# A change to a kernel

A Trainium2 kernel in Tile for eight cores. Each change is traced through the code before it is run; then its result is given, and at the end why.

## The inputs

From the reference program:

~~~python
kernel_name = 'mk_xattn_ffn_d1_seqx_r8_c86f24'
~~~

The reference program's inputs, by name, type and shape, before any split over the cores:

~~~text
x: bfloat16 [16, 128, 256]
ctx_1024: bfloat16 [16, 128, 128]
fside_BxSx2_0: bfloat16 [16, 128, 2]
L0_xattn_Wq: bfloat16 [256, 256]
L0_xattn_Wkv: bfloat16 [128, 512]
L0_xattn_Wout: bfloat16 [256, 256]
L0_xattn_bout: bfloat16 [256]
L0_ffn_gate_w: bfloat16 [256, 8]
L0_ffn_gate_b: bfloat16 [8]
L0_ffn_w1: bfloat16 [8, 256, 1024]
L0_ffn_b1: bfloat16 [8, 1024]
L0_ffn_w2: bfloat16 [8, 1024, 256]
L0_ffn_b2: bfloat16 [8, 256]
~~~

## The kernel

This version passes the check below.

~~~python
import numpy as np
import ml_dtypes
import concourse.bass as bass
import concourse.tile as tile
from concourse import mybir
from concourse.libnrt import PhysicalAddress, get_dma_mask_from_physical
from concourse.replica_groups import logical_to_physical_core_id
BF = mybir.dt.bfloat16
F32 = mybir.dt.float32
I32 = mybir.dt.int32
I16 = mybir.dt.int16
U32 = mybir.dt.uint32
ACTF = mybir.ActivationFunctionType
ALU = mybir.AluOpType
ENG = mybir.EngineType
ALL = ("core_a", "core_b", "hbm")
T = 256
OFF = 256
SCALE = float(1.0 / np.sqrt(8.0))
SAFE = 60.0
BOUT = 8
def input_shard_spec():
    return {
        "x": (ALL, None, None),
        "ctx_1024": (ALL, None, None),
        "fside_BxSx2_0": (ALL, None, None),
    }
def _constants():
    p = np.arange(128)
    ident = np.eye(128)
    before = (p[:, None] < p[None, :]).astype(np.float64) - OFF * ident
    hsel = (p[:, None] // 8 == np.arange(-48, 64)[None, :]).astype(np.float64)
    headmask = ((p[:, None] % 32) // 8 == np.arange(4)[None, :]).astype(np.float64)
    cb = np.concatenate([ident, before, hsel, headmask], axis=1).astype(ml_dtypes.bfloat16)
    expand = np.zeros((16, 2, 2, 128))
    for c in range(2):
        for b in range(2):
            for d in range(128):
                pf = (d % 8) // 2
                sign = 1.0 if c == 0 or d % 2 == 1 else -1.0
                expand[c * 8 + b * 4 + pf, c, b, d] = sign
    expand = expand.reshape(16, 512).astype(ml_dtypes.bfloat16)
    turn = np.zeros((2, 2, 4, 2))
    turn[0, :, :, 0] = 1.0 / (2 * np.pi)
    turn[0, :, :, 1] = 0.01 / (2 * np.pi)
    turn[1, 0] = 0.25
    cf = np.concatenate([turn.reshape(-1), np.arange(8), [-0.5, -0.5]])
    cf = np.broadcast_to(cf, (128, cf.size)).astype(np.float32)
    cf = np.ascontiguousarray(cf).view(ml_dtypes.bfloat16)
    return np.ascontiguousarray(np.concatenate([cf, cb], axis=1)), expand
def kernel(tc, ins, outs):
    nc = tc.nc
    out = outs[0]
    cb_np, ex_np = _constants()
    cb_d = nc.inline_tensor(cb_np, name="const_bf")
    ex_d = nc.inline_tensor(ex_np, name="const_ex")
    mm = nc.tensor.matmul
    V, S, P, G = nc.vector, nc.scalar, nc.tensor, nc.gpsimd
    with (
        tc.sbuf_pool(name="sb", bufs=1) as sb,
        tc.sbuf_pool(name="wk", bufs=2) as wk,
        tc.psum_pool(name="pb", bufs=2) as pbig,
        tc.psum_pool(name="pq", bufs=2) as pq,
        tc.psum_pool(name="pm0", bufs=1) as pm0,
        tc.psum_pool(name="pm1", bufs=1) as pm1,
        tc.manual_schedule(engines={ENG.PE, ENG.Activation, ENG.DVE, ENG.Pool, ENG.SP}),
    ):
        def m0(shape, name, dtype=F32):
            return pm0.tile(shape, dtype, name=name, tag="m0")
        def big(shape, name, dtype=F32):
            return pbig.tile(shape, dtype, name=name, tag="big")
        def m1(shape, name, dtype=F32):
            return pm1.tile(shape, dtype, name=name, tag="m1")
        warm_t = sb.tile([128, 512], BF, name="warm_t")
        V.memset(warm_t[:], 0.0)
        x = sb.tile([128, 2, 256], BF, name="x")
        nc.sync.dma_start(out=x[:], in_=ins["x"].rearrange("b p d -> p b d"))
        pos = sb.tile([128, 4], BF, name="pos")
        nc.sync.dma_start(out=pos[:].rearrange("p (b q) -> p b q", b=2),
                          in_=ins["fside_BxSx2_0"].rearrange("b p d -> p b d"))
        cb = sb.tile([128, 84 + 372], BF, name="cb")
        nc.sync.dma_start(out=cb[:], in_=cb_d[:, :])
        wq = sb.tile([128, 2, 256], BF, name="wq")
        nc.sync.dma_start(out=wq[:], in_=ins["L0_xattn_Wq"].rearrange("(c p) n -> p c n", p=128))
        wkv = sb.tile([128, 512], BF, name="wkv")
        nc.sync.dma_start(out=wkv[:], in_=ins["L0_xattn_Wkv"][:, :])
        ctx = sb.tile([128, 2, 128], BF, name="ctx")
        nc.sync.dma_start(out=ctx[:], in_=ins["ctx_1024"].rearrange("b p d -> p b d"))
        ex = sb.tile([16, 2, 2, 128], BF, name="ex")
        nc.sync.dma_start(out=ex[:].rearrange("p a b d -> p (a b d)"), in_=ex_d[:, :])
        wo = sb.tile([128, 2, 256], BF, name="wo")
        nc.sync.dma_start(out=wo[:], in_=ins["L0_xattn_Wout"].rearrange("(c p) n -> p c n", p=128))
        ones = sb.tile([128, 128], BF, name="ones")
        G.memset(ones[:], 1.0)
        onesf = sb.tile([64, 1], F32, name="onesf")
        G.memset(onesf[:], 1.0)
        b1 = sb.tile([128, 128], BF, name="b1")
        G.memset(b1[:], 0.0)
        b2 = sb.tile([128, 256], BF, name="b2")
        G.memset(b2[:], 0.0)
        vaug = sb.tile([128, 2, 32, 9], BF, name="vaug")
        V.memset(vaug[:, :, :, 8:9], 1.0)
        gw = sb.tile([128, 2, 8], BF, name="gw")
        gb = sb.tile([128, 8], BF, name="gb")
        boc = sb.tile([128, 2], BF, name="boc")
        G.dma_start(out=gw[:], in_=ins["L0_ffn_gate_w"].rearrange("(c p) n -> p c n", p=128))
        G.dma_start(out=boc[:], in_=ins["L0_xattn_bout"].rearrange("(c p) -> p c", p=128))
        G.dma_start(out=gb[:], in_=ins["L0_ffn_gate_b"][:].unsqueeze(0).to_broadcast([128, 8]))
        G.dma_start(out=b2[BOUT:BOUT + 1, :], in_=ins["L0_xattn_bout"][:].unsqueeze(0))
        nc.sync.dma_start(out=b1[0:64, :], in_=ins["L0_ffn_b1"].rearrange("e (c f) -> (e c) f", f=128))
        nc.sync.dma_start(out=b2[0:8, :], in_=ins["L0_ffn_b2"][:, :])
        w1 = sb.tile([128, 8, 2, 1024], BF, name="w1")
        w2 = sb.tile([128, 8, 8, 256], BF, name="w2")
        for e in range(8):
            nc.sync.dma_start(out=w1[:, e], in_=ins["L0_ffn_w1"][e].rearrange("(c p) f -> p c f", p=128))
            nc.sync.dma_start(out=w2[:, e], in_=ins["L0_ffn_w2"][e].rearrange("(c p) d -> p c d", p=128))
        turn_m = cb[:, 0:32].bitcast(F32)
        turn_a = cb[:, 32:64].bitcast(F32)
        iota8 = cb[:, 64:80].bitcast(F32)
        mhalf = cb[:, 80:84].bitcast(F32)
        ident = cb[:, 84:212]
        before = cb[:, 212:340]
        hsel = cb[:, 340:452]
        hmask = cb[:, 452:456]
        def warm(n, alloc):
            w_p = alloc([128, 512], "w_p")
            for _ in range(n):
                mm(w_p[:], lhsT=warm_t[:, 0:128], rhs=warm_t[:], start=True, stop=True)
        junk = sb.tile([128, 4], F32, name="junk")
        S.activation(out=junk[:, 0:1], in_=warm_t[:, 0:1], func=ACTF.Sin)
        warm(6, m0)
        st = sb.tile([128, 2, 6], F32, name="st")
        mv = sb.tile([128, 2, 2], F32, name="mv")
        rstd = sb.tile([128, 2], F32, name="rstd")
        xn = sb.tile([128, 2, 256], BF, name="xn")
        for b in range(2):
            V.bn_stats(out=st[:, b], in_=x[:, b])
        for b in range(2):
            V.bn_aggr(out=mv[:, b], in_=st[:, b])
        u = sb.tile([128, 16], F32, name="u")
        ui = sb.tile([128, 16], I32, name="ui")
        V.tensor_tensor(out=u[:].rearrange("p (c q f) -> p c q f", c=2, q=4),
                        in0=pos[:].unsqueeze(1).unsqueeze(3).to_broadcast([128, 2, 4, 2]),
                        in1=turn_m.rearrange("p (c q f) -> p c q f", c=2, q=4), op=ALU.mult)
        G.tensor_scalar(out=rstd[:], in0=mv[:, :, 1], scalar1=1e-5, scalar2=None, op0=ALU.add)
        G.tensor_tensor(out=rstd[:], in0=rstd[:], in1=mhalf, op=ALU.pow)
        V.tensor_tensor(out=u[:], in0=u[:], in1=turn_a, op=ALU.add)
        V.tensor_copy(out=ui[:], in_=u[:])
        V.tensor_tensor(out=u[:], in0=u[:], in1=ui[:], op=ALU.subtract)
        V.scalar_tensor_tensor(out=u[:], in0=u[:], scalar=0.5, in1=u[:], op0=ALU.is_gt, op1=ALU.subtract)
        wqs = sb.tile([128, 2, 128, 2], BF, name="wqs")
        wks = sb.tile([128, 128, 2], BF, name="wks")
        wqv = wq[:].rearrange("p c (n t) -> p c n t", t=2)
        wkv_ = wkv[:, 0:256].rearrange("p (n t) -> p n t", t=2)
        cs = sb.tile([128, 16], BF, name="cs")
        for t in range(2):
            S.copy(out=wqs[:, :, :, t], in_=wqv[:, :, :, 1 - t])
        xT = sb.tile([128, 2, 2, 128], BF, name="xT")
        xT_p = m1([128, 4, 128], "xT_p", BF)
        for b in range(2):
            for c in range(2):
                P.transpose(xT_p[:, 2 * b + c], x[:, b, c * 128:(c + 1) * 128], ident)
        S.activation(out=cs[:], in_=u[:], func=ACTF.Sin, scale=-6.283184)
        gmid_p = m0([128, 8], "gmid_p")
        for c in range(2):
            mm(gmid_p[:], lhsT=ones[:], rhs=gw[:, c], start=c == 0, stop=c == 1)
        cm = sb.tile([128, 8], F32, name="cm")
        V.tensor_scalar(out=cm[:], in0=gmid_p[:], scalar1=1.0 / 256, scalar2=None, op0=ALU.mult)
        for t in range(2):
            G.tensor_copy(out=wks[:, :, t], in_=wkv_[:, :, 1 - t])
        hm4 = sb.tile([128, 4, 128], BF, name="hm4")
        G.tensor_copy(out=hm4[:], in_=hmask.unsqueeze(2).to_broadcast([128, 4, 128]))
        bor = sb.tile([128, 2, 128], BF, name="bor")
        G.tensor_copy(out=bor[:], in_=boc[:].unsqueeze(2).to_broadcast([128, 2, 128]))
        brow = sb.tile([128, 128], BF, name="brow")
        G.tensor_copy(out=brow[:], in_=ident[:, BOUT:BOUT + 1].to_broadcast([128, 128]))
        iota = sb.tile([128, 2 * T], I16, name="iota")
        G.iota(iota[:], pattern=[[1, 2 * T]], base=-OFF, channel_multiplier=0)
        slots = sb.tile([128, T], BF, name="slots")
        G.tensor_copy(out=slots[:], in_=iota[:, 0:T])
        wqsf = wqs[:].rearrange("p c n t -> p c (n t)")
        wksf = wks[:].rearrange("p n t -> p (n t)")
        for b in range(2):
            V.tensor_scalar(out=xn[:, b], in0=x[:, b], scalar1=mv[:, b, 0:1], scalar2=rstd[:, b:b + 1],
                            op0=ALU.subtract, op1=ALU.mult)
        gwf = sb.tile([128, 2, 8], F32, name="gwf")
        gwp = sb.tile([128, 2, 2, 8], BF, name="gwp")
        warm(2, big)
        csT_p = m0([16, 128], "csT_p", BF)
        P.transpose(csT_p[:], cs[:], ident)
        csT = sb.tile([16, 128], BF, name="csT")
        S.copy(out=csT[:], in_=csT_p[:])
        xnT = sb.tile([128, 2, 2, 128], BF, name="xnT")
        xnT_p = [pbig.tile([128, 2, 128], BF, name=f"xnT_p{b}", tag="big") for b in range(2)]
        ctxT = sb.tile([128, 2, 128], BF, name="ctxT")
        tab = sb.tile([128, 2, 2, 128], BF, name="tab")
        for c in range(2):
            P.transpose(xnT_p[0][:, c], xn[:, 0, c * 128:(c + 1) * 128], ident)
        V.tensor_copy(out=xnT[:, 0], in_=xnT_p[0][:])
        V.tensor_copy(out=xT[:].rearrange("p b c t -> p (b c t)"), in_=xT_p[:].rearrange("p a t -> p (a t)"))
        ctxT_p = m0([128, 2, 128], "ctxT_p", BF)
        for b in range(2):
            P.transpose(ctxT_p[:, b], ctx[:, b], ident)
        S.copy(out=ctxT[:], in_=ctxT_p[:])
        tab_t = pbig.tile([128, 2, 512], F32, name="tab_p", tag="big")
        tab_p = [tab_t[:, b, 0:256].rearrange("p (c t) -> p c t", c=2) for b in range(2)]
        for c in range(2):
            mm(tab_p[0][:, c], lhsT=ex[:, c, 0], rhs=csT[:], start=True, stop=True)
        S.copy(out=tab[:, :, 0], in_=tab_p[0])
        for c in range(2):
            P.transpose(xnT_p[1][:, c], xn[:, 1, c * 128:(c + 1) * 128], ident)
        V.tensor_copy(out=xnT[:, 1], in_=xnT_p[1][:])
        warm(1, m0)
        for c in range(2):
            mm(tab_p[1][:, c], lhsT=ex[:, c, 1], rhs=csT[:], start=True, stop=True)
        S.copy(out=tab[:, :, 1], in_=tab_p[1])
        S.activation(out=junk[:, 1:2], in_=warm_t[:, 0:1], func=ACTF.Exp)
        rot = [[sb.tile([128, 2, 128], BF, name=f"rot{b}{c}") for c in range(2)] for b in range(2)]
        bd = [[sb.tile([128, 4, 128], BF, name=f"bd{b}{c}") for c in range(2)] for b in range(2)]
        pt = [[sb.tile([128, 16, 128], BF, name=f"pt{b}{c}") for c in range(2)] for b in range(2)]
        sq = [[sb.tile([128, 2, 128], BF, name=f"sq{b}{c}") for c in range(2)] for b in range(2)]
        qkp = {}
        def project(b, c):
            qk_p = qkp[b, c] = pq.tile([128, 2, 2, 128], F32, name="qk_p", tag="qk")
            for s, wq_ in enumerate((wq[:], wqsf)):
                for kc in range(2):
                    mm(qk_p[:, s, 0], lhsT=wq_[:, kc, c * 128:(c + 1) * 128], rhs=xnT[:, b, kc],
                       start=kc == 0, stop=kc == 1)
            for s, wk_ in enumerate((wkv[:, 0:256], wksf)):
                mm(qk_p[:, s, 1], lhsT=wk_[:, c * 128:(c + 1) * 128], rhs=ctxT[:, b], start=True, stop=True)
        rt = {}
        def rope_mult(b, c):
            t1 = rt[b, c] = wk.tile([128, 2, 2, 128], BF, name="t1")
            V.tensor_tensor(out=t1[:], in0=qkp[b, c][:],
                            in1=tab[:, :, b].unsqueeze(2).to_broadcast([128, 2, 2, 128]), op=ALU.mult)
        def rope_add(b, c):
            t1 = rt[b, c]
            V.tensor_tensor(out=rot[b][c][:], in0=t1[:, 0], in1=t1[:, 1], op=ALU.add)
        def rope_spread(b, c):
            V.tensor_tensor(out=bd[b][c][:], in0=rot[b][c][:, 0].unsqueeze(1).to_broadcast([128, 4, 128]),
                            in1=hm4[:], op=ALU.mult)
            G.tensor_tensor(out=sq[b][c][:], in0=rot[b][c][:], in1=rot[b][c][:], op=ALU.mult)
        def scores(i):
            b, c, g2 = i // 4, i // 2 % 2, i % 2
            s_p = pbig.tile([128, 2, 512], F32, name="s_p", tag="big")
            for gg in range(2):
                g = 2 * g2 + gg
                mm(s_p[:, gg], lhsT=rot[b][c][32 * g:32 * g + 32, 1],
                   rhs=bd[b][c][32 * g:32 * g + 32].rearrange("p j t -> p (j t)"), start=True, stop=True)
            S.activation(out=pt[b][c][:, 8 * g2:8 * g2 + 8].rearrange("p h t -> p (h t)"),
                         in_=s_p[:].rearrange("p a n -> p (a n)"), func=ACTF.Exp, scale=SCALE)
        def value_projection(b):
            v_p = m1([128, 256], "v_p")
            mm(v_p[:], lhsT=ctxT[:, b], rhs=wkv[:, 256:512], start=True, stop=True)
            return v_p
        def value_copy(b, v_p):
            V.tensor_copy(out=vaug[:, b, :, 0:8], in_=v_p[:].rearrange("p (h d) -> p h d", d=8))
        project(0, 0)
        rope_mult(0, 0)
        rope_add(0, 0)
        project(0, 1)
        woT_p = m1([128, 2, 2, 128], "woT_p", BF)
        for c in range(2):
            for i in range(2):
                P.transpose(woT_p[:, c, i], wo[:, i, c * 128:(c + 1) * 128], ident)
        warm(5, m0)
        woT = sb.tile([128, 2, 256], BF, name="woT")
        S.copy(out=woT[:].rearrange("p c n -> p (c n)"), in_=woT_p[:].rearrange("p c i n -> p (c i n)"))
        V.tensor_tensor(out=gwf[:], in0=gw[:], in1=cm[:].unsqueeze(1).to_broadcast([128, 2, 8]), op=ALU.subtract)
        rope_spread(0, 0)
        V.tensor_copy(out=gwp[:, 0], in_=gwf[:])
        scores(0)
        rope_mult(0, 1)
        V.tensor_tensor(out=gwp[:, 1], in0=gwf[:], in1=gwp[:, 0], op=ALU.subtract)
        rope_add(0, 1)
        rope_spread(0, 1)
        scores(1)
        project(1, 0)
        v_p = value_projection(0)
        warm(1, m0)
        scores(2)
        scores(3)
        project(1, 1)
        rope_mult(1, 0)
        value_copy(0, v_p)
        rope_add(1, 0)
        rope_spread(1, 0)
        wgp = sb.tile([128, 2, 2, 8], BF, name="wgp")
        wg_p = m1([128, 2, 8], "wg_p")
        for i in range(2):
            k = 0
            for hl in range(2):
                for c in range(2):
                    mm(wg_p[:, i], lhsT=woT[:, c, i * 128:(i + 1) * 128], rhs=gwp[:, hl, c], start=k == 0, stop=k == 3)
                    k += 1
        scores(4)
        rope_mult(1, 1)
        V.tensor_copy(out=wgp[:, 0], in_=wg_p[:])
        scores(5)
        rope_add(1, 1)
        V.tensor_tensor(out=wgp[:, 1], in0=wg_p[:], in1=wgp[:, 0], op=ALU.subtract)
        warm(1, m0)
        x2, ap, att, aT = [], {}, {}, {}
        xn2 = [sb.tile([128, 256], BF, name=f"xn2_{b}") for b in range(2)]
        eg = [sb.tile([128, 2, 16], BF, name=f"eg{b}") for b in range(2)]
        wt = [sb.tile([128, 2], F32, name=f"wt{b}") for b in range(2)]
        dl = [sb.tile([128, 1], F32, name=f"dl{b}") for b in range(2)]
        lgs = {}
        x2s = sb.tile([128, 2, 256], F32, name="x2s")
        def values(b, c, alloc=m0):
            a_p = ap[b, c] = alloc([128, 16, 9], "a_p")
            for h in range(16):
                mm(a_p[:, h], lhsT=pt[b][c][:, h], rhs=vaug[:, b, 16 * c + h], start=True, stop=True)
        def weigh_values(b, c):
            a_p = ap[b, c]
            rec = wk.tile([128, 16], F32, name="rec")
            V.reciprocal(out=rec[:], in_=a_p[:, :, 8])
            att[b, c] = wk.tile([128, 16, 8], BF, name="att")
            V.tensor_tensor(out=att[b, c][:], in0=a_p[:, :, 0:8], in1=rec[:].unsqueeze(2).to_broadcast([128, 16, 8]),
                            op=ALU.mult)
        def turned(b, c):
            aT_p = m1([128, 128], "aT_p", BF)
            P.transpose(aT_p[:], att[b, c][:].rearrange("p h d -> p (h d)"), ident)
            aT[b, c] = wk.tile([128, 128], BF, name="aT")
            V.tensor_copy(out=aT[b, c][:], in_=aT_p[:])
        def base(b):
            x2t = pq.tile([128, 264], F32, name=f"x2_{b}", tag="qk")
            x2.append(x2t[:, 0:256])
            lgs[b] = x2t[:, 256:264]
        def base_mm(b):
            mm(x2[b], lhsT=ident, rhs=x[:, b], start=True, stop=False, skip_group_check=True)
            mm(x2[b], lhsT=brow[:], rhs=b2[:], start=False, stop=False, skip_group_check=True)
        def gate_base(b):
            for hl in range(2):
                for c in range(2):
                    for l in (xT[:, b, c], bor[:, c]):
                        mm(lgs[b], lhsT=l, rhs=gwp[:, hl, c], start=False, stop=False, skip_group_check=True)
        def project_out(b, c):
            mm(x2[b], lhsT=aT[b, c][:], rhs=wo[:, c], start=False, stop=c == 1, skip_group_check=True)
        def gate_out(b, c):
            for hl in range(2):
                mm(lgs[b], lhsT=aT[b, c][:], rhs=wgp[:, hl, c], start=False, stop=c == 1 and hl == 1,
                   skip_group_check=True)
        far, isfar = {}, sb.tile([64, 1], F32, name="isfar")
        afar = sb.tile([1, 1], I32, name="afar")
        def lengths():
            far["p"] = m0([64, 2, 256], "far_p")
            for b in range(2):
                for c in range(2):
                    i = 2 * b + c
                    mm(far["p"][:, 0], lhsT=hsel[:, 48 - 16 * i:112 - 16 * i], rhs=sq[b][c][:].rearrange("p a t -> p (a t)"),
                       start=i == 0, stop=i == 3)
        def longest():
            mx = wk.tile([64, 2], F32, name="mx")
            V.reduce_max(out=mx[:], in_=far["p"][:, 0].rearrange("p (a t) -> p a t", a=2), axis=mybir.AxisListType.X)
            V.tensor_scalar(out=isfar[:], in0=mx[:, 0:1], scalar1=mx[:, 1:2], scalar2=(SAFE / SCALE) ** 2,
                            op0=ALU.mult, op1=ALU.is_gt)
        def any_far():
            mm(far["p"][0:1, 1, 0:1], lhsT=isfar[:], rhs=onesf[:], start=True, stop=True)
        st2 = [sb.tile([128, 6], F32, name=f"st2_{b}") for b in range(2)]
        mv2 = [sb.tile([128, 2], F32, name=f"mv2_{b}") for b in range(2)]
        rs2 = [sb.tile([128, 1], F32, name=f"rs2_{b}") for b in range(2)]
        nm2 = [sb.tile([128, 1], F32, name=f"nm2_{b}") for b in range(2)]
        lg = [sb.tile([128, 8], F32, name=f"lg{b}") for b in range(2)]
        top = [sb.tile([128, 8], F32, name=f"top{b}") for b in range(2)]
        tix = [sb.tile([128, 8], U32, name=f"tix{b}") for b in range(2)]
        def norm(b):
            V.bn_stats(out=st2[b][:], in_=x2[b])
            V.bn_aggr(out=mv2[b][:], in_=st2[b][:])
        def inverse_std(b):
            G.tensor_scalar(out=rs2[b][:], in0=mv2[b][:, 1:2], scalar1=1e-5, scalar2=None, op0=ALU.add)
            G.tensor_tensor(out=rs2[b][:], in0=rs2[b][:], in1=mhalf[:, 0:1], op=ALU.pow)
        def logit(b):
            V.scalar_tensor_tensor(out=lg[b][:], in0=lgs[b], scalar=rs2[b][:], in1=gb[:], op0=ALU.mult, op1=ALU.add)
        def largest(b):
            V.max(out=top[b][:], in_=lg[b][:])
        def winners(b):
            V.max_index(out=tix[b][:], in_max=top[b][:], in_values=lg[b][:])
        def choose(b):
            i8 = iota8.unsqueeze(1).to_broadcast([128, 2, 8])
            t2 = tix[b][:, 0:2].unsqueeze(2).to_broadcast([128, 2, 8])
            V.tensor_tensor(out=eg[b][:, :, 0:8], in0=i8, in1=t2, op=ALU.is_equal)
            V.tensor_tensor(out=eg[b][:, :, 8:16], in0=i8, in1=t2, op=ALU.is_gt)
        def normalise(b):
            G.tensor_scalar(out=nm2[b][:], in0=mv2[b][:, 0:1], scalar1=-1.0, scalar2=rs2[b][:], op0=ALU.mult, op1=ALU.mult)
            S.activation(out=xn2[b][:], in_=x2[b], func=ACTF.Identity, scale=rs2[b][:], bias=nm2[b][:])
            S.copy(out=x2s[:, b], in_=x2[b])
        def margin(b):
            G.tensor_tensor(out=dl[b][:], in0=top[b][:, 0:1], in1=top[b][:, 1:2], op=ALU.subtract)
        def weigh_experts(b):
            th = wk.tile([128, 1], F32, name="th")
            S.activation(out=th[:], in_=dl[b][:], func=ACTF.Tanh, scale=0.5)
            G.tensor_scalar(out=wt[b][:, 0:1], in0=th[:], scalar1=0.5, scalar2=0.5, op0=ALU.mult, op1=ALU.add)
            G.tensor_scalar(out=wt[b][:, 1:2], in0=th[:], scalar1=-0.5, scalar2=0.5, op0=ALU.mult, op1=ALU.add)
        values(0, 0)
        rope_spread(1, 1)
        v_p = value_projection(1)
        scores(6)
        weigh_values(0, 0)
        for b in range(2):
            base(b)
            base_mm(b)
            gate_base(b)
        value_copy(1, v_p)
        turned(0, 0)
        values(0, 1)
        weigh_values(0, 1)
        scores(7)
        gate_out(0, 0)
        project_out(0, 0)
        turned(0, 1)
        values(1, 0)
        weigh_values(1, 0)
        S.activation(out=junk[:, 2:3], in_=warm_t[:, 0:1], func=ACTF.Gelu_apprx_tanh)
        values(1, 1, big)
        gate_out(0, 1)
        project_out(0, 1)
        weigh_values(1, 1)
        norm(0)
        inverse_std(0)
        turned(1, 0)
        lengths()
        longest()
        turned(1, 1)
        gate_out(1, 0)
        project_out(1, 0)
        gate_out(1, 1)
        project_out(1, 1)
        any_far()
        warm(2, big)
        logit(0)
        V.tensor_copy(out=afar[:], in_=far["p"][0:1, 1, 0:1])
        V.bn_stats(out=st2[1][:], in_=x2[1])
        largest(0)
        V.bn_aggr(out=mv2[1][:], in_=st2[1][:])
        inverse_std(1)
        winners(0)
        def exact():
            rots = sb.tile([128, 4, 2, 128], BF, name="rots")
            atts = sb.tile([128, 4, 128], BF, name="atts")
            hots = sb.tile([128, 16, 128], BF, name="hots")
            for b in range(2):
                for c in range(2):
                    V.tensor_copy(out=rots[:, 2 * b + c], in_=rot[b][c][:])
            V.tensor_scalar(out=hots[:], in0=ident[:, 0:16].unsqueeze(2).to_broadcast([128, 16, 128]), scalar1=-1.0,
                            scalar2=None, op0=ALU.mult)
            with tc.For_i(0, 4) as i:
                r = wk.tile([128, 2, 128], BF, name="r")
                V.tensor_copy(out=r[:], in_=rots[:, bass.ds(i, 1)].rearrange("p o a t -> p (o a) t"))
                va = wk.tile([128, 16, 9], BF, name="va")
                V.tensor_copy(out=va[:], in_=vaug[:].rearrange("p b h d -> p (b h) d")[:, bass.ds(i * 16, 16)])
                sp = [wk.tile([128, 4, 128], BF, name=f"sp{a}") for a in range(2)]
                for a in range(2):
                    V.tensor_tensor(out=sp[a][:], in0=r[:, a].unsqueeze(1).to_broadcast([128, 4, 128]), in1=hm4[:],
                                    op=ALU.mult)
                mx = wk.tile([128, 16], F32, name="rowmax")
                for g2 in range(2):
                    s_p = big([128, 8, 128], "s_p")
                    for gg in range(2):
                        g = slice(64 * g2 + 32 * gg, 64 * g2 + 32 * gg + 32)
                        mm(s_p[:, 4 * gg:4 * gg + 4], lhsT=r[g, 0], rhs=sp[1][g], start=True, stop=True)
                    V.reduce_max(out=mx[:, 8 * g2:8 * g2 + 8], in_=s_p[:], axis=mybir.AxisListType.X)
                mxb = wk.tile([128, 128], BF, name="mxb")
                V.memset(mxb[:], 0.0)
                V.tensor_copy(out=mxb[:, 0:16], in_=mx[:])
                mx_p = m1([128, 128], "mx_p", BF)
                P.transpose(mx_p[:], mxb[:], ident)
                mxT = wk.tile([128, 128], BF, name="mxT")
                V.tensor_copy(out=mxT[:], in_=mx_p[:])
                less = wk.tile([128, 16, 128], BF, name="less")
                V.tensor_tensor(out=less[:], in0=mxT[:].unsqueeze(1).to_broadcast([128, 16, 128]), in1=hots[:], op=ALU.mult)
                pe = wk.tile([128, 16, 128], BF, name="pe")
                for g2 in range(2):
                    s_p = big([128, 8, 128], "s_p")
                    for gg in range(2):
                        h = 8 * g2 + 4 * gg
                        g = slice(8 * h, 8 * h + 32)
                        mm(s_p[:, 4 * gg:4 * gg + 4], lhsT=r[g, 1], rhs=sp[0][g], start=True, stop=False)
                        mm(s_p[:, 4 * gg:4 * gg + 4], lhsT=ones[:], rhs=less[:, h:h + 4], start=False, stop=True)
                    S.activation(out=pe[:, 8 * g2:8 * g2 + 8], in_=s_p[:], func=ACTF.Exp, scale=SCALE)
                a_p = m1([128, 16, 9], "a_p")
                for h in range(16):
                    mm(a_p[:, h], lhsT=pe[:, h], rhs=va[:, h], start=True, stop=True)
                rec = wk.tile([128, 16], F32, name="rec")
                V.reciprocal(out=rec[:], in_=a_p[:, :, 8])
                V.tensor_tensor(out=atts[:, bass.ds(i, 1)].rearrange("p o (h d) -> p (o h) d", d=8), in0=a_p[:, :, 0:8],
                                in1=rec[:].unsqueeze(2).to_broadcast([128, 16, 8]), op=ALU.mult)
            S.activation(out=junk[:, 3:4], in_=warm_t[:, 0:1], func=ACTF.Gelu_apprx_tanh)
            for b in range(2):
                base_mm(b)
                gate_base(b)
                for c in range(2):
                    aT_p = m1([128, 128], "aT_p", BF)
                    P.transpose(aT_p[:], atts[:, 2 * b + c], ident)
                    aT[b, c] = wk.tile([128, 128], BF, name="aT")
                    V.tensor_copy(out=aT[b, c][:], in_=aT_p[:])
                    gate_out(b, c)
                    project_out(b, c)
                norm(b)
                inverse_std(b)
            logit(0)
            largest(0)
            winners(0)
        flag = nc.values_load(afar[0:1, 0:1], engines=[ENG.PE, ENG.Activation, ENG.DVE, ENG.Pool, ENG.SP], min_val=0,
                              max_val=64, skip_runtime_bounds_check_because="a count of at most 64 heads")
        with tc.If(flag > 0):
            exact()
        warm(4, big)
        choose(0)
        normalise(0)
        mk0 = sb.tile([128, 16], BF, name="mk0")
        G.tensor_tensor(out=mk0[:], in0=eg[0][:, 0], in1=eg[0][:, 1], op=ALU.add)
        rk_p = m0([128, 32], "rk_p")
        mm(rk_p[:, 16:32], lhsT=ones[:], rhs=mk0[:], start=True, stop=False, skip_group_check=True)
        mm(rk_p[:, 8:16], lhsT=ones[:], rhs=mk0[:, 0:8], start=False, stop=False, skip_group_check=True)
        mm(rk_p[:, 0:8], lhsT=before, rhs=mk0[:, 0:8], start=False, stop=False, skip_group_check=True)
        logit(1)
        largest(1)
        winners(1)
        choose(1)
        normalise(1)
        for k in range(2):
            mm(rk_p[:, 16:32], lhsT=ones[:], rhs=eg[1][:, k], start=False, stop=False, skip_group_check=True)
            mm(rk_p[:, 8:16], lhsT=before, rhs=eg[1][:, k, 0:8], start=False, stop=k == 1, skip_group_check=True)
        for b in range(2):
            margin(b)
        for b in range(2):
            weigh_experts(b)
        warm(1, big)
        y_p = [pq.tile([128, 2, T], F32, name=f"y_p{i}", tag="qk") for i in range(2)]
        for i in range(2):
            mm(y_p[i][:].rearrange("p c t -> p (c t)"), lhsT=warm_t[:, 0:128], rhs=warm_t[:], start=True, stop=True)
        cnt = sb.tile([1, 16], I32, name="cnt")
        V.tensor_scalar(out=cnt[:], in0=rk_p[0:1, 16:32], scalar1=1.0, scalar2=None, op0=ALU.max)
        rk = sb.tile([128, 32], F32, name="rk")
        V.tensor_copy(out=rk[:], in_=rk_p[:])
        bas = sb.tile([1, 8], I32, name="bas")
        V.tensor_copy(out=bas[:], in_=rk_p[0:1, 24:32])
        n_of, b_of, bd_of = {}, {}, {}
        why = "a count of tokens lies in 1..256 and a start in 0..512 by construction"
        def load_counts(q):
            for eng, name in ((ENG.DVE, "dve"), (ENG.PE, "pe"), (ENG.Activation, "act")):
                _, vals = nc.values_load_multi_w_load_instructions(
                    cnt[0:1, 4 * q:4 * q + 4], engines=[eng], min_val=1, max_val=T,
                    skip_runtime_bounds_check_because=why)
                for i, v in enumerate(vals):
                    n_of[name, 4 * q + i] = v
            _, vals = nc.values_load_multi_w_load_instructions(
                bas[0:1, 4 * q:4 * q + 4], engines=[ENG.Activation], min_val=0, max_val=2 * T,
                skip_runtime_bounds_check_because=why)
            for i, v in enumerate(vals):
                b_of[4 * q + i] = v
            if q == 1:
                _, vals = nc.values_load_multi_w_load_instructions(
                    bas[0:1, 7:8], engines=[ENG.DVE], min_val=0, max_val=2 * T,
                    skip_runtime_bounds_check_because=why)
                bd_of[7] = vals[0]
        yT = [sb.tile([128, 3 * T], BF, name=f"yT{c}") for c in range(2)]
        hs, xs, sels = {}, {}, {}
        def select(e):
            n = n_of["dve", e]
            r1, r2 = V.shape_register(2 * e), V.shape_register(2 * e + 1)
            V.move_shape([r1, r2], [[(1, n)], [(1, n), (T, 2)]])
            sels[e] = wk.tile([128, 2, T], BF, name="sel", bufs=3)
            for b in range(2):
                V.tensor_scalar(out=sels[e][:, b].shape_from_register(r1), in0=slots[:].shape_from_register(r1),
                                scalar1=rk[:, 8 * b + e:8 * b + e + 1], scalar2=None, op0=ALU.is_equal)
        def gather(e):
            n = n_of["pe", e]
            r2 = V.shape_register(2 * e + 1)
            p1, p2, p3, p4 = (P.shape_register(4 * e + i) for i in range(4))
            P.move_shape([p1, p2, p3, p4], [[(1, n)], [(0, n), (1, 2)], [(1, n), (T, 2)], [(0, n)]])
            g_p = m0([128, 2, T], "g_p")
            for c in range(2):
                for b in range(2):
                    mm(g_p[:, c].shape_from_register(p1), lhsT=xn2[b][:, c * 128:(c + 1) * 128],
                       rhs=sels[e][:, b].shape_from_register(p1), start=b == 0, stop=b == 1)
            xs[e] = wk.tile([128, 2, T], BF, name="xs")
            V.tensor_copy(out=xs[e][:].shape_from_register(r2), in_=g_p[:].shape_from_register(r2))
        def first(e, half):
            p1, p2, p3, _ = (P.shape_register(4 * e + i) for i in range(4))
            a1 = S.shape_register(e)
            if half == 0:
                S.move_shape([a1], [[(1, n_of["act", e]), (T, 4)]])
                hs[e] = wk.tile([128, 8, T], BF, name="hs")
            h_p = pbig.tile([128, 4, T], F32, name="h_p", tag="big")
            for q in range(2):
                k = 8 * e + 4 * half + 2 * q
                mm(h_p[:, 2 * q:2 * q + 2].shape_from_register(p3), lhsT=b1[:],
                   rhs=ident[:, k:k + 2].unsqueeze(2).to_broadcast([128, 2, T]).shape_from_register(p2),
                   start=True, stop=False, skip_group_check=True)
            for f4 in range(4):
                fc = 4 * half + f4
                for c in range(2):
                    mm(h_p[:, f4].shape_from_register(p1), lhsT=w1[:, e, c, fc * 128:(fc + 1) * 128],
                       rhs=xs[e][:, c].shape_from_register(p1), start=False, stop=c == 1, skip_group_check=True)
            S.activation(out=hs[e][:, 4 * half:4 * half + 4].shape_from_register(a1),
                         in_=h_p[:].shape_from_register(a1), func=ACTF.Gelu_apprx_tanh)
        def second(e, meanwhile=None):
            p1 = P.shape_register(4 * e)
            yo = [y_p[e % 2][:, 0], y_p[e % 2][:, 1]] if e < 7 else [y_p[1][:, 0], m1([128, T], "y_q")[:]]
            if e == 7:
                mm(yo[1], lhsT=warm_t[:, 0:128], rhs=warm_t[:, 0:T], start=True, stop=True, skip_group_check=True)
            for c in range(2):
                for fc in range(8):
                    mm(yo[c].shape_from_register(p1), lhsT=w2[:, e, fc, c * 128:(c + 1) * 128],
                       rhs=hs[e][:, fc].shape_from_register(p1), start=fc == 0, stop=fc == 7, skip_group_check=True)
                if e == 7 and c == 0:
                    S.copy(out=yT[0][:, bass.ds(b_of[e], T)], in_=yo[0])
                elif e == 7:
                    V.tensor_copy(out=yT[1][:, bass.ds(bd_of[e], T)], in_=yo[1])
                    meanwhile()
            if e < 7:
                for c in (1, 0):
                    S.copy(out=yT[c][:, bass.ds(b_of[e], T)], in_=yo[c])
        ct = sb.tile([128, 4, 2, 128], BF, name="ct")
        A = sb.tile([128, 2, 2, 2 * T], BF, name="A")
        sk = sb.tile([128, 2, 2], F32, name="sk")
        prod = sb.tile([128, 2, 2, 8], F32, name="prod")
        srk = sb.tile([128, 2, 8], F32, name="srk")
        def slot_ids():
            G.tensor_tensor(out=srk[:], in0=rk[:, 0:16].rearrange("p (b e) -> p b e", b=2),
                            in1=rk[:, 24:32].unsqueeze(1).to_broadcast([128, 2, 8]), op=ALU.add)
            for b in range(2):
                G.tensor_tensor(out=prod[:, b], in0=eg[b][:, :, 0:8],
                                in1=srk[:, b].unsqueeze(1).to_broadcast([128, 2, 8]), op=ALU.mult)
            V.reduce_sum(out=sk[:], in_=prod[:], axis=mybir.AxisListType.X)
        cmb = sb.tile([128, 2, 128], BF, name="cmb")
        G.memset(cmb[:], 0.0)
        cmbT = sb.tile([128, 2, 128], BF, name="cmbT")
        c2 = sb.tile([128, 2, 2, 8], F32, name="c2")
        def expert_weights():
            for b in range(2):
                for k in range(2):
                    G.tensor_scalar(out=c2[:, b, k], in0=eg[b][:, k, 0:8], scalar1=wt[b][:, k:k + 1], scalar2=None,
                                    op0=ALU.mult)
            G.tensor_tensor(out=cmb[:, :, 0:8], in0=c2[:, :, 0], in1=c2[:, :, 1], op=ALU.add)
        def turn_weights():
            cm_p = m1([128, 2, 128], "cm_p", BF)
            for b in range(2):
                P.transpose(cm_p[:, b], cmb[:, b], ident)
            V.tensor_copy(out=cmbT[:], in_=cm_p[:])
        def weigh(b):
            for k in range(2):
                V.tensor_scalar(out=A[:, b, k], in0=iota[:], scalar1=sk[:, b, k:k + 1],
                                scalar2=wt[b][:, k:k + 1], op0=ALU.is_equal, op1=ALU.mult)
        def combine_tile(s):
            ct_p = m1([128, 2, 128], "ct_p")
            for b in range(2):
                for k in range(2):
                    mm(ct_p[:, b], lhsT=A[:, b, k, s * 128:(s + 1) * 128], rhs=ident, start=k == 0, stop=k == 1)
            V.tensor_copy(out=ct[:, s], in_=ct_p[:])
        y = [[sb.tile([128, 2, 128], BF, name=f"y{h}{c}") for c in range(2)] for h in range(2)]
        def turn_back(half, c, yp):
            for s in range(2):
                P.transpose(yp[:, s], yT[c][:, (2 * half + s) * 128:(2 * half + s + 1) * 128], ident)
        def combine(half, c, b):
            for s in range(2):
                mm(o_p[b][:, c], lhsT=ct[:, 2 * half + s, b], rhs=y[half][c][:, s],
                   start=False, stop=half == 1 and c == 1 and s == 1, skip_group_check=True)
        load_counts(0)
        select(0)
        select(1)
        gather(0)
        for e in range(8):
            first(e, 0)
            if e == 1:
                load_counts(1)
            if e < 7:
                gather(e + 1)
            if e < 6:
                select(e + 2)
            if e == 1:
                slot_ids()
                expert_weights()
            if e in (2, 3):
                weigh(e - 2)
            if e == 6:
                combine_tile(3)
            if e == 3:
                turn_weights()
            first(e, 1)
            if e:
                second(e - 1)
            if e in (4, 5, 6):
                combine_tile(e - 4)
        o = [sb.tile([128, 256], BF, name=f"o{b}") for b in range(2)]
        o_p = [None, None]
        yp = {}
        def first_half():
            o_p[0] = pq.tile([128, 2, 128], F32, name="o_p0", tag="qk")
            o_p[1] = big([128, 2, 128], "o_p1")
            for b in range(2):
                mm(o_p[b][:].rearrange("p c d -> p (c d)"), lhsT=cmbT[:, b], rhs=b2[:], start=True, stop=False,
                   skip_group_check=True)
            yp[0, 0], yp[0, 1] = m0([128, 2, 128], "yp00", BF), big([128, 2, 128], "yp01", BF)
            for c in range(2):
                turn_back(0, c, yp[0, c])
        second(7, first_half)
        S.copy(out=y[0][0][:], in_=yp[0, 0][:])
        V.tensor_copy(out=y[0][1][:], in_=yp[0, 1][:])
        yp[1, 0] = m1([128, 2, 128], "yp10", BF)
        turn_back(1, 0, yp[1, 0])
        S.copy(out=y[1][0][:], in_=yp[1, 0][:])
        yp[1, 1] = m0([128, 2, 128], "yp11", BF)
        turn_back(1, 1, yp[1, 1])
        V.tensor_copy(out=y[1][1][:], in_=yp[1, 1][:])
        for c in range(2):
            for b in range(2):
                combine(0, c, b)
        for b in range(2):
            combine(1, 0, b)
        for b in range(2):
            combine(1, 1, b)
            V.tensor_tensor(out=o[b][:], in0=o_p[b][:].rearrange("p c d -> p (c d)"), in1=x2s[:, b], op=ALU.add)
        groups = ((1, 4), (4, 8))
        parts = [(b, lo, hi) for b in range(2) for lo, hi in groups]
        ev = [sb.tile([128, hi - lo, 256], BF, name=f"ev{b}{lo}") for b, lo, hi in parts]
        for part in ev:
            G.memset(part[:], 0.0)
        rows = out.rearrange("(r b) p d -> b p r d", b=2)
        for b in range(2):
            nc.scalar.dma_start(out=rows[b, :, 0], in_=o[b][:])
        def route(arm, rank):
            first = arm.logical - arm.logical % 8
            src, dst = (logical_to_physical_core_id(first + r, arm.node_id_4) for r in (rank, 0))
            pa = PhysicalAddress.from_phys(dst, node_id=arm.node_id_4)
            return pa.pnc, pa.rid, get_dma_mask_from_physical(src, dst)
        with tc.collective(replica_groups=[list(range(8))], shared_outs=[part[:] for part in ev], sems=4) as cc:
            for arm in tc.SwitchCoreId([ENG.Pool]):
                me = arm.logical % 8
                pid, rid, mask = route(arm, me)
                if me == 0:
                    cc.wait_entry_barrier(synchronizes=[])
                for i, (b, lo, hi) in enumerate(parts):
                    if lo <= me < hi:
                        cc.remote_dma(ev[i][:, me - lo], o[b][:], remote_sem=cc.sems[i], pid=pid, routing_id=rid,
                                      dma_engine_mask=mask)
                    elif me == 0:
                        cc.wait_inc(cc.sems[i], sum(bin(route(arm, r)[2]).count("1") for r in range(lo, hi)),
                                    acquire=[ev[i][:]])
        for i, (b, lo, hi) in enumerate(parts):
            nc.sync.dma_start(out=rows[b, :, lo:hi], in_=ev[i][:])
~~~

## The check

Each version is built for the chip and then run in the instruction-level simulator with its race detector on. The run must end, and the outputs must be finite and agree with the reference within bounds. A version can fail by a data race, a semaphore race, a deadlock, NaN or inf, wrong values, a read of memory that it has not written, or a refusal by the build. The simulator fills memory that was never written with NaN and refuses most reads of bytes that still belong to an earlier tile. Tile gives a tile its slot at its first write; tiles of one tag take their slots in the order in which the code first writes them, while other ready work may be reordered; a deadlock over slots is found when the kernel is built. The race detector takes semaphore waits and drains, with what follows from them, as order. Queue order serves between TensorE's matmuls and transposes, except in the row-tile case below; on another engine it does not order a compute instruction's write after an earlier compute instruction's read, whatever the distance. It also counts as data races, when nothing orders them, two engines on one PSUM bank and 32-partition quadrant, reads included; two matmuls from different row tiles of one tiling mode into one bank and quadrant; and two Pool instructions in which different Q7 cores both read or both write the same 16 partitions, the cores being counted from each operand's start partition. A wait on an engine's compute instruction covers its earlier compute instructions. Most reads of SBUF or PSUM bytes last written under another tensor's name are refused, padding included.

## Change 1, to the kernel above

~~~diff
--- before.py
+++ after.py
@@ -29,7 +29,7 @@
     p = np.arange(128)
     ident = np.eye(128)
     before = (p[:, None] < p[None, :]).astype(np.float64) - OFF * ident
-    hsel = (p[:, None] // 8 == np.arange(-48, 64)[None, :]).astype(np.float64)
+    hsel = (p[:, None] // 8 == np.arange(16)[None, :]).astype(np.float64)
     headmask = ((p[:, None] % 32) // 8 == np.arange(4)[None, :]).astype(np.float64)
     cb = np.concatenate([ident, before, hsel, headmask], axis=1).astype(ml_dtypes.bfloat16)
     expand = np.zeros((16, 2, 2, 128))
@@ -78,7 +78,7 @@
         pos = sb.tile([128, 4], BF, name="pos")
         nc.sync.dma_start(out=pos[:].rearrange("p (b q) -> p b q", b=2),
                           in_=ins["fside_BxSx2_0"].rearrange("b p d -> p b d"))
-        cb = sb.tile([128, 84 + 372], BF, name="cb")
+        cb = sb.tile([128, 84 + 276], BF, name="cb")
         nc.sync.dma_start(out=cb[:], in_=cb_d[:, :])
         wq = sb.tile([128, 2, 256], BF, name="wq")
         nc.sync.dma_start(out=wq[:], in_=ins["L0_xattn_Wq"].rearrange("(c p) n -> p c n", p=128))
@@ -92,8 +92,6 @@
         nc.sync.dma_start(out=wo[:], in_=ins["L0_xattn_Wout"].rearrange("(c p) n -> p c n", p=128))
         ones = sb.tile([128, 128], BF, name="ones")
         G.memset(ones[:], 1.0)
-        onesf = sb.tile([64, 1], F32, name="onesf")
-        G.memset(onesf[:], 1.0)
         b1 = sb.tile([128, 128], BF, name="b1")
         G.memset(b1[:], 0.0)
         b2 = sb.tile([128, 256], BF, name="b2")
@@ -120,8 +118,8 @@
         mhalf = cb[:, 80:84].bitcast(F32)
         ident = cb[:, 84:212]
         before = cb[:, 212:340]
-        hsel = cb[:, 340:452]
-        hmask = cb[:, 452:456]
+        hsel = cb[:, 340:356]
+        hmask = cb[:, 356:360]
         def warm(n, alloc):
             w_p = alloc([128, 512], "w_p")
             for _ in range(n):
@@ -218,7 +216,9 @@
         rot = [[sb.tile([128, 2, 128], BF, name=f"rot{b}{c}") for c in range(2)] for b in range(2)]
         bd = [[sb.tile([128, 4, 128], BF, name=f"bd{b}{c}") for c in range(2)] for b in range(2)]
         pt = [[sb.tile([128, 16, 128], BF, name=f"pt{b}{c}") for c in range(2)] for b in range(2)]
-        sq = [[sb.tile([128, 2, 128], BF, name=f"sq{b}{c}") for c in range(2)] for b in range(2)]
+        fold = sb.tile([128, 4, 2, 8], BF, name="fold")
+        size = sb.tile([128, 4, 2], BF, name="size")
+        reach = sb.tile([128, 4], BF, name="reach")
         qkp = {}
         def project(b, c):
             qk_p = qkp[b, c] = pq.tile([128, 2, 2, 128], F32, name="qk_p", tag="qk")
@@ -239,7 +239,14 @@
         def rope_spread(b, c):
             V.tensor_tensor(out=bd[b][c][:], in0=rot[b][c][:, 0].unsqueeze(1).to_broadcast([128, 4, 128]),
                             in1=hm4[:], op=ALU.mult)
-            G.tensor_tensor(out=sq[b][c][:], in0=rot[b][c][:], in1=rot[b][c][:], op=ALU.mult)
+            i = 2 * b + c
+            half = 64
+            folded = rot[b][c]
+            while half >= 8:
+                nxt = wk.tile([128, 2, half], BF, name=f"fold{half}") if half > 8 else fold[:, i]
+                G.tensor_tensor(out=nxt[:] if half > 8 else nxt, in0=folded[:, :, 0:half], in1=folded[:, :, half:2 * half],
+                                op=ALU.abs_max)
+                folded, half = nxt, half // 2
         def scores(i):
             b, c, g2 = i // 4, i // 2 % 2, i % 2
             s_p = pbig.tile([128, 2, 512], F32, name="s_p", tag="big")
@@ -341,22 +348,16 @@
             for hl in range(2):
                 mm(lgs[b], lhsT=aT[b, c][:], rhs=wgp[:, hl, c], start=False, stop=c == 1 and hl == 1,
                    skip_group_check=True)
-        far, isfar = {}, sb.tile([64, 1], F32, name="isfar")
+        far = sb.tile([1, 1], F32, name="far")
         afar = sb.tile([1, 1], I32, name="afar")
         def lengths():
-            far["p"] = m0([64, 2, 256], "far_p")
-            for b in range(2):
-                for c in range(2):
-                    i = 2 * b + c
-                    mm(far["p"][:, 0], lhsT=hsel[:, 48 - 16 * i:112 - 16 * i], rhs=sq[b][c][:].rearrange("p a t -> p (a t)"),
-                       start=i == 0, stop=i == 3)
-        def longest():
-            mx = wk.tile([64, 2], F32, name="mx")
-            V.reduce_max(out=mx[:], in_=far["p"][:, 0].rearrange("p (a t) -> p a t", a=2), axis=mybir.AxisListType.X)
-            V.tensor_scalar(out=isfar[:], in0=mx[:, 0:1], scalar1=mx[:, 1:2], scalar2=(SAFE / SCALE) ** 2,
-                            op0=ALU.mult, op1=ALU.is_gt)
-        def any_far():
-            mm(far["p"][0:1, 1, 0:1], lhsT=isfar[:], rhs=onesf[:], start=True, stop=True)
+            V.reduce_max(out=size[:], in_=fold[:], axis=mybir.AxisListType.X)
+            V.tensor_tensor(out=reach[:], in0=size[:, :, 0], in1=size[:, :, 1], op=ALU.mult)
+            far_p = m0([1, 64], "far_p")
+            for i in range(4):
+                mm(far_p[:, 16 * i:16 * i + 16], lhsT=reach[:, i:i + 1], rhs=hsel, start=True, stop=True)
+            V.reduce_max(out=far[:], in_=far_p[:], axis=mybir.AxisListType.X)
+            V.tensor_scalar(out=afar[:], in0=far[:], scalar1=SAFE / SCALE, scalar2=None, op0=ALU.is_gt)
         st2 = [sb.tile([128, 6], F32, name=f"st2_{b}") for b in range(2)]
         mv2 = [sb.tile([128, 2], F32, name=f"mv2_{b}") for b in range(2)]
         rs2 = [sb.tile([128, 1], F32, name=f"rs2_{b}") for b in range(2)]
@@ -420,20 +421,17 @@
         inverse_std(0)
         turned(1, 0)
         lengths()
-        longest()
         turned(1, 1)
         gate_out(1, 0)
         project_out(1, 0)
         gate_out(1, 1)
         project_out(1, 1)
-        any_far()
-        warm(2, big)
+        warm(4, big)
+        V.bn_stats(out=st2[1][:], in_=x2[1])
         logit(0)
-        V.tensor_copy(out=afar[:], in_=far["p"][0:1, 1, 0:1])
-        V.bn_stats(out=st2[1][:], in_=x2[1])
-        largest(0)
         V.bn_aggr(out=mv2[1][:], in_=st2[1][:])
         inverse_std(1)
+        largest(0)
         winners(0)
         def exact():
             rots = sb.tile([128, 4, 2, 128], BF, name="rots")
@@ -502,10 +500,10 @@
             largest(0)
             winners(0)
         flag = nc.values_load(afar[0:1, 0:1], engines=[ENG.PE, ENG.Activation, ENG.DVE, ENG.Pool, ENG.SP], min_val=0,
-                              max_val=64, skip_runtime_bounds_check_because="a count of at most 64 heads")
+                              max_val=1, skip_runtime_bounds_check_because="the result of a comparison")
         with tc.If(flag > 0):
             exact()
-        warm(4, big)
+        warm(3, big)
         choose(0)
         normalise(0)
         mk0 = sb.tile([128, 16], BF, name="mk0")
~~~

### Trace

1. Hunks in order.
 - `hsel` constant: 112 columns become 16.
 - `cb` width: 84 + 372 becomes 84 + 276.
 - `onesf` and its memset are removed.
 - Views `hsel` and `hmask` become columns 340:356 and 356:360.
 - The four `sq` tiles go; `fold` [128,4,2,8], `size` [128,4,2] and `reach` [128,4] come, all bf16 in `sb`.
 - `rope_spread`: one Pool square becomes a chain of Pool `abs_max` instructions, with new `wk` tags `fold64`, `fold32`, `fold16`.
 - `far` becomes a [1,1] tile; `lengths` is rewritten around `far_p` [1,64] on tag `m0`; `longest` and `any_far` go.
 - Call order: `bn_stats` for batch 1 moves before `logit(0)`, and `largest(0)` moves after `inverse_std(1)`; `warm(2, big)` becomes 4.
 - `values_load` gets max_val=1; the later `warm(4, big)` becomes 3.

2. Constant layout. `turn` holds 2·2·4·2 = 32 floats, plus 8 and 2, so 42 floats or 84 bf16. `ident` is 128, `before` 128, `hsel` 16, `headmask` 4: 276. The sum of 360 matches the tile and the DMA. `ident` at 84:212 and `before` at 212:340 do not move. `hsel` fills 340:356 and `hmask` 356:360. `hm4` therefore still copies the head mask.

3. The fold loop, for b=0, c=0, i=0.
 - Trip half=64: `nxt` is `fold64` [128,2,64], with inputs `rot[:, :, 0:64]` and `[64:128]`.
 - Trip half=32: `fold32` from the two halves of `fold64`.
 - Trip half=16: `fold16` [128,2,16] from `fold32`.
 - Trip half=8: `nxt` is the view `fold[:, 0]`, [128,2,8], from columns 0:8 and 8:16 of `fold16`.
 - Then half=4 and the loop ends; the view is never indexed again.
 
 The conditional `out=nxt[:] if half > 8 else nxt` fits both kinds. For i=3 the target is `fold[:, 3]`. All four i are written, by `rope_spread` (0,0), (0,1), (1,0) and (1,1), each called before `lengths`. Every byte of `fold` is written before the first read.

4. Does the Pool chain race with itself? Each step reads what the preceding Pool step wrote. The Trainium skill warns that Pool order is no barrier between Q7 cores. Every operand here starts at partition 0 and spans 128, so core k reads the 16 partitions it wrote. Tile also tracks these tiles and emits the waits. The `wk` tags have two slots: the third call reuses the slot of the first, whose readers are earlier Pool instructions with a tracked release. No later instruction has to run before that release, so there is neither race nor cycle.

5. Operand legality. Pool touches SBUF bf16 only here. `abs_max` is a two-input elementwise ALU op; the kernel already uses `ALU.pow`, `is_gt` and `subtract` on Pool. The Trainium skill does not say which ALU ops Pool accepts, so some chance of a refusal stays. `V.reduce_max` writes bf16 from bf16: a maximum selects an input exactly and accumulates nothing in low precision. Shapes are [128,4,2,8] to [128,4,2].

6. Values. After `abs_max` the entries are max |rot| over groups of tokens, none negative. `size` is the maximum per partition, tile i and side: side 0 for queries, side 1 for keys. `reach` multiplies them per dimension. The matmul sums 8 partitions per head through `hsel` (p // 8 == column, 16 heads). That sum bounds every |q·k| of the head, rotation included. It is compared with SAFE / SCALE = 60·2.83, about 170. bf16 rounding moves the bound by about a percent, far inside the space between 60 and the fp32 exp overflow near 88. The flag can be raised more often than under the old norm product, since the maxima of different tokens combine. If raised, `exact()` recomputes attention with the row maximum removed, so the result should stay right either way. With entries near unit size the sum would be about 8·2.7², near 58, below 170.

7. The matmuls. `lhsT=reach[:, i:i+1]` is K=128, M=1; `rhs=hsel` is N=16; the output is `far_p[0:1, 16i:16i+16]`. Trips i=0..3 cover columns 0..63. Each has `start=True`, and each `first_mm` clears only written bits and keeps data, as the Trainium skill's PSUM page states. No group accumulates across calls, so the columns of earlier trips survive. `V.reduce_max` then reads 64 written columns of one partition.

8. The slot of `far_p`. Tag `m0` has one slot. The previous holder is `a_p` of `values(1, 0)`, read by `weigh_values(1, 0)`, which V issues earlier. The next holder is `rk_p`, first written after the `If`; it waits for the reduce into `far`, also earlier in program order. In between, `warm(4, big)` uses `big`, not `m0`.

9. Can PE and V wait on each other inside `lengths`? V order: weigh_values(1,1), norm(0), copy of `turned(1,0)`, reduce into `size`, `reach`, reduce of `far_p`, `afar`, copy of `turned(1,1)`. PE order: transpose (1,0), four matmuls, transpose (1,1), gate and output matmuls. The V copy of (1,0) needs only the first transpose. The matmuls need `reach`, which needs Pool's folds. The Pool order is the folds of (1,1), then `inverse_std(0)`, with the folds depending only on `rope_add(1, 1)`, issued far earlier on V. All edges point forward.

10. Bank conflicts. `far_p` is touched by PE, then V. The `m1` bank of `aT_p` is a separate tile. The moved `bn_stats` on `x2[1]` follows `project_out(1, 1)`, which tracked data orders; `logit(0)` reads the bank of `x2_0`, whose last matmuls were `gate_out(0, 1)` and `project_out(0, 1)`. `largest(0)` still follows `logit(0)`, and `winners(0)` follows `largest(0)`.

11. The flag. `afar` is int32 and written by V from an SBUF scalar comparison, value 0 or 1, within max_val=1. Five engines load it after that write. Nothing uses `sq`, `onesf`, `isfar` or `far["p"]` any more.

12. Space shrinks: four `sq` tiles of 512 B leave, while 2·(256+128+64) = 896 B and the small tiles enter.

13. Weighing. No race, cycle, unwritten read or wrong index was found. The riskiest new access is the Pool chain through `fold64`..`fold16`, closed by the tracked tiles and matching partitions; the remaining doubt is whether the build accepts `abs_max` on Pool, followed by an `exact()` branch taken more often. The forecast is a pass.

Verdict before the run: it passes the check (chance of passing: 77 in 100).

### Result

The version was refused by the build.

~~~text
AssertionError: tensor_tensor on nc.gpsimd: abs_max with in0 dt.bfloat16, in1 dt.bfloat16 and out dt.bfloat16 has no Pool-engine datapath: with a floating-point out the Pool engine runs only pow, or add, subtract and mult on floating-point inputs (neuron-cc: NCC_IBIR766 "the Pool engine only supports pow/add/subtract/mult for float TensorTensor", or NCC_IXCG966 / NCC_IXCG083 when in0 is a 32- or 64-bit integer); use nc.vector.tensor_tensor
~~~

## Trying a fix

The message refuses `abs_max` on `nc.gpsimd` with bfloat16 inputs and output: for a floating-point output, Pool's `tensor_tensor` has only pow, add, subtract and mult. The added `G.tensor_tensor` in the loop of `rope_spread` is that instruction, already on its first trip, `half` = 64, from `rot` into `fold64`. Step 5 left this refusal open, but leaned on `is_gt`, which the kernel runs only on V. The removed line squared with mult, which Pool has. The repair has to supply an engine with `abs_max`; the message names `nc.vector.tensor_tensor`. One line issues all four trips for each of the four tiles, so changing its engine mends all 16 instructions and keeps the fold and its bound.

~~~diff
--- before.py
+++ after.py
@@ -245,5 +245,5 @@
             while half >= 8:
                 nxt = wk.tile([128, 2, half], BF, name=f"fold{half}") if half > 8 else fold[:, i]
-                G.tensor_tensor(out=nxt[:] if half > 8 else nxt, in0=folded[:, :, 0:half], in1=folded[:, :, half:2 * half],
+                V.tensor_tensor(out=nxt[:] if half > 8 else nxt, in0=folded[:, :, 0:half], in1=folded[:, :, half:2 * half],
                                 op=ALU.abs_max)
                 folded, half = nxt, half // 2
~~~

Every fold now runs on V after `rope_add`, which V issues earlier, and before `lengths`, so no wait points backward. Tile tracks the `wk` slots, whose readers are also on V; no tile or byte is added. All inputs start at partition 0. What remains is a fault that the refusal hid: the bf16 `reduce_max`, the `far_p` path, or the `exact()` branch if the looser bound raises the flag. These weigh little. Chance of passing: 86 in 100.

The patched version stopped with an error in the simulator.

~~~text
concourse.bass_interp.WorkerFailure: Worker process crashed during simulation: 1 (exit code 1), 2 (exit code 1), 3 (exit code 1), 4 (exit code 1), 5 (exit code 1), 6 (exit code 1), 7 (exit code 1), 8 (exit code 1)
Worker 1 raised NotImplementedError: DVE TensorTensor out=[dt.bfloat16@fold64_306_set:[[128, 128], [1, 128]]] in=[dt.bfloat16@rot00_259_set:[[256, 128], [128, 2], [1, 64]], dt.bfloat16@rot00_259_set+64:[[256, 128], [128, 2], [1, 64]]] op=AluOpType.abs_max  update:S[DVE_88]++1 layer=timed_kernel: abs_max has no VectorE implementation on trn2 (neuron-cc rejects it); use GpSimd
(The other workers' errors are in this exception's `raised`, and on stderr.)
~~~

### A second try, on top of the first

The first try found the right refusal, but its patch fell short: the build's refusal is gone, and Worker 1 now says that `abs_max` has no VectorE implementation. Its output `fold64` has rows of 128 elements and its inputs are `rot00` at offsets 0 and 64, so this is the first trip of `rope_spread(0, 0)`. The message's advice to use GpSimd leads back to the first refusal, which is final for bfloat16. The added `op=ALU.abs_max` is therefore the fault on either engine. A repair has to supply magnitudes without that op. The larger of a value and its negative is its magnitude, exact in bfloat16; formed once into `mag`, it leaves a plain maximum for all four trips. Two-operator instructions already run on V, and `max` is an elementwise op there too.

~~~diff
--- before.py
+++ after.py
@@ -242,9 +242,10 @@
             i = 2 * b + c
             half = 64
-            folded = rot[b][c]
+            folded = wk.tile([128, 2, 128], BF, name="mag")
+            V.scalar_tensor_tensor(out=folded[:], in0=rot[b][c][:], scalar=-1.0, in1=rot[b][c][:], op0=ALU.mult, op1=ALU.max)
             while half >= 8:
                 nxt = wk.tile([128, 2, half], BF, name=f"fold{half}") if half > 8 else fold[:, i]
                 V.tensor_tensor(out=nxt[:] if half > 8 else nxt, in0=folded[:, :, 0:half], in1=folded[:, :, half:2 * half],
-                                op=ALU.abs_max)
+                                op=ALU.max)
                 folded, half = nxt, half // 2
         def scores(i):
~~~

No `abs_max` is left, and the maximum of magnitudes gives the same `fold` values, none negative. The new `mag` tag takes two slots of 512 B per partition, and its writer and reader both run on V, where Tile adds the waits, so no cycle arises. The run stopped at the first fold, so the bf16 `reduce_max`, the `far_p` reduction and the looser bound are still untested; they carry most of the remaining risk. Chance of passing: 86 in 100.

The patched version passed the check.

The pass confirms that negation and `max` replace `abs_max`, and that the bf16 `reduce_max` and the `far_p` path hold in the check; the patched version was not run on a chip. Whether the flag was ever raised is not shown. The patch cures the fault with the same bound. It gives up the change's placement of the folds on Pool: V now issues five more instructions for each of the four tiles. Both tries call the new bound looser; it is not always so. Maxima of different tokens can make it larger than the norm product, but a query and a key whose large entries lie in different dimensions make it smaller. It still bounds every |q·k|.

## Why change 1 failed

Two rules decide the case. The build's rule: a Pool `tensor_tensor` with a floating-point output is limited to a short list of operations, whatever the schedule or the data. The simulator's rule, seen once the first was met: on trn2 VectorE has no `abs_max` either. The old `rope_spread` met both, since its one Pool instruction squared with `ALU.mult` and needed no magnitude operation.

On a chip. The build refuses this version, so no program exists and nothing reaches a chip.

The trace in hindsight. Step 5 went wrong. It lists "`ALU.pow`, `is_gt` and `subtract` on Pool" as precedent for `abs_max`. The printed kernel has no `is_gt` on `G`: each `ALU.is_gt` there is a `V` call. Its Pool `tensor_tensor` calls use only pow, mult, add and subtract, so a list of them would have shown `abs_max` as the first operation outside it, though the printed code alone did not prove a refusal. Step 5 named the doubt, and step 13 kept it as the remaining one, but both let it weigh too little. Both asked only about Pool; the first try showed that moving the same operation to V does not help.

Step 6 says that the flag can be raised more often, which holds; step 13 turns this into a branch "taken more often", which no result shows. Step 12 counts correctly for change 1: each `sq` tile is 2·128·2 = 512 B per partition, so four are 2048 B, against 896 B for the two slots of the `wk` folds and a little for the small tiles. The patched version adds 1024 B for the two slots of `mag`, and it still passed.

To carry over. When a change brings in a new ALU op, check first that the engine has it for that instruction and dtype: a Pool `tensor_tensor` with a floating-point output has only pow, add, subtract and mult, the last three on floating-point inputs, and an op refused there may be missing on V too. Calls of other ops, forms or engines are no precedent.
